# A change to a kernel

A Trainium2 kernel in raw Bass. Each change is traced through the code before it is run; then its result is given, and at the end why.

## The inputs

From the reference program:

~~~python
kernel_name = 'mk_conv_seq_d1_conv_nhwc256_f00ea6'
~~~

The reference program's inputs, by name, type and shape:

~~~text
x: float32 [16, 64, 64, 256]
L0_conv_qkv_w: float32 [256, 768]
L0_conv_qkv_b: float32 [768]
L0_conv_proj_w: float32 [256, 256]
L0_conv_proj_b: float32 [256]
L0_conv_n1_w: float32 [256]
L0_conv_n1_b: float32 [256]
L0_conv_n2_w: float32 [256]
L0_conv_n2_b: float32 [256]
L0_conv_mlp_w1: float32 [256, 512]
L0_conv_mlp_b1: float32 [512]
L0_conv_mlp_w2: float32 [512, 256]
L0_conv_mlp_b2: float32 [256]
~~~

## The kernel

This version passes the check below.

~~~python
from contextlib import ExitStack
import numpy as np
import concourse.bass as bass
from concourse import mybir
ALU = mybir.AluOpType
ACT = mybir.ActivationFunctionType
F32 = mybir.dt.float32
F16 = mybir.dt.float16
BF16 = mybir.dt.bfloat16
U32 = mybir.dt.uint32
AX = mybir.AxisListType
P = 128
IMAGES, SIDE, C = 16, 64, 256
HEADS = 8
HD = C // HEADS
HID = 2 * C
G = C // P
PAIRS = HEADS // 2
TS = 8
WIN = TS + 2
NK = WIN * WIN
NQ = TS * TS
TILES = SIDE // TS
BPI = SIDE // TS
BANDS = IMAGES * BPI
TOK = TS * SIDE
XROWS = WIN
XTOK = XROWS * SIDE
PITCH = SIDE + 2
PADTOK = XROWS * PITCH
HALF = TILES // 2 * NK
VW = 2 * HD + 1
MT = HID // P
WS = 16.0
INV = 1.0 / WS
M0 = 32
MASKED_Q, MASKED_K = -32768.0, 32768.0
KPAD = P - NK
SIGN, MAGNITUDE = 0x80000000, 0x7FFFFFFF
N_LOADS = 15 + 2 * PAIRS
N_ZERO = 22
V_BV, V_ALL = 1, 23
B_S, B_ST, B_V, B_AV = 3, 4, 6, 7
OT_COLS = slice(3 * P, 4 * P)
P_BANK = [1, 2]
X_BANK = [0, 1, 2]
OUT_BANK = [0, 0]
IN_BANK = [1, 2, 0, 1]
Q_BANK = [0, 1]
K_PARTS = [(0, 0), (1, 0), (0, 1), (1, 1)]
K_BANK = [2, 2, 0, 1]
def bfloat16_bits(a):
    return (np.ascontiguousarray(a, np.float32).view(np.uint32) >> 16).astype(np.uint16)
def constants():
    ident = np.eye(P, dtype=np.float32)
    marks = np.zeros((P, WIN, WIN), np.float32)
    for r in range(WIN):
        marks[r, r, :] = MASKED_K
        marks[WIN + r, :, r] = MASKED_K
    marks = marks.reshape(P, 1, NK)
    key_scores = np.repeat(marks, PAIRS, axis=1)
    key_probs = np.concatenate([key_scores, np.zeros((P, PAIRS, KPAD), np.float32)], axis=2)
    for p in range(PAIRS):
        key_probs[[M0 + p, M0 + PAIRS + p], p, :NK] = -1.0
    query = np.zeros((BPI, 2 * WIN, TILES, 2, TS, TS), np.float32)
    for b in range(BPI):
        for q in range(TS):
            first = min(max(TS * b + q - 1, 0), SIDE - 3)
            for r in range(WIN):
                if not first <= TS * b - 1 + r < first + 3:
                    query[b, r, :, :, q, :] = MASKED_Q
    for c in range(TILES):
        for q in range(TS):
            first = min(max(TS * c + q - 1, 0), SIDE - 3)
            for r in range(WIN):
                if not first <= TS * c - 1 + r < first + 3:
                    query[:, WIN + r, c, :, :, q] = MASKED_Q
    return {
        "ident": ident,
        "ident16": bfloat16_bits(np.eye(P)),
        "key_scores": bfloat16_bits(key_scores.reshape(P, PAIRS * NK)),
        "key_probs": bfloat16_bits(key_probs.reshape(P, PAIRS * P)),
        "query_mask": bfloat16_bits(query.reshape(BPI, 2 * WIN, TILES * P)),
    }
def build(nc, x, qkv_w, qkv_b, proj_w, proj_b, n1_w, n1_b, n2_w, n2_b, mlp_w1, mlp_b1, mlp_w2, mlp_b2,
          ident_c, ident16_c, key_scores_c, key_probs_c, query_mask_c, out):
    x_rows = x.rearrange("i r j c -> (i r j) c")
    out_rows = out.rearrange("i r j c -> (i r j) c")
    with ExitStack() as ctx:
        def sb(name, shape, dt):
            return ctx.enter_context(nc.sbuf_tensor(name, shape, dt))
        def sem(name):
            return ctx.enter_context(nc.semaphore(name))
        ps = ctx.enter_context(nc.psum_tensor("ps", [P, 8, 512], F32))
        ident = sb("ident", [P, P], F32)
        ident16 = sb("ident16", [P, P], BF16)
        key_scores = sb("key_scores", [P, PAIRS, NK], BF16)
        key_probs = sb("key_probs", [P, PAIRS, P], BF16)
        wqkv = sb("wqkv", [P, G, 3 * C], F32)
        wproj = sb("wproj", [P, 2, C], F32)
        w1 = sb("w1", [P, G, HID], F32)
        w2 = sb("w2", [P, MT, C], F32)
        wqkv_hi, wqkv_lo = sb("wqkv_hi", [P, G, 3 * C], F16), sb("wqkv_lo", [P, G, 3 * C], F16)
        wproj_hi, wproj_lo = sb("wproj_hi", [P, 2, C], F16), sb("wproj_lo", [P, 2, C], F16)
        w1_hi, w1_lo = sb("w1_hi", [P, G, HID], F16), sb("w1_lo", [P, G, HID], F16)
        w2_hi, w2_lo = sb("w2_hi", [P, MT, C], F16), sb("w2_lo", [P, MT, C], F16)
        n1w, n1b = sb("n1w", [P, G], F32), sb("n1b", [P, G], F32)
        n2w, n2b = sb("n2w", [P, G], F32), sb("n2b", [P, G], F32)
        bv_in, bv = sb("bv_in", [P, 2], F32), sb("bv", [P, 2], F32)
        b1_in, b1 = sb("b1_in", [P, MT], F32), sb("b1", [P, MT], F32)
        bqk_in, bqk = sb("bqk_in", [P, 2 * G], F32), sb("bqk", [P, 2 * G], F32)
        bp_in, bp = sb("bp_in", [P, G], F32), sb("bp", [P, G], F32)
        b2 = sb("b2", [P, C], F32)
        xin = [sb(f"xin{i}", [P, XTOK // P, C], F32) for i in range(2)]
        xT = [sb(f"xT{i}", [P, G, XROWS, PITCH], F32) for i in range(2)]
        a_hi = [sb(f"a_hi{i}", [P, G, TILES * NK + KPAD], F16) for i in range(2)]
        a_lo = [sb(f"a_lo{i}", [P, G, TILES * NK + KPAD], F16) for i in range(2)]
        k_hi = [sb(f"k_hi{i}", [P, G, TILES * NK + KPAD], F16) for i in range(2)]
        k_lo = [sb(f"k_lo{i}", [P, G, TILES * NK + KPAD], F16) for i in range(2)]
        q_hi = [sb(f"q_hi{i}", [P, G, TILES, 4, NQ], F16) for i in range(2)]
        q_lo = [sb(f"q_lo{i}", [P, G, TILES, 4, NQ], F16) for i in range(2)]
        qmask = [sb(f"qmask{i}", [P, TILES, P], BF16) for i in range(2)]
        o_hi = [sb(f"o_hi{i}", [P, 2, TOK], F16) for i in range(2)]
        o_lo = [sb(f"o_lo{i}", [P, 2, TOK], F16) for i in range(2)]
        v_hi = [sb(f"v_hi{i}", [P, PAIRS, VW], F16) for i in range(2)]
        v_lo = [sb(f"v_lo{i}", [P, PAIRS, VW], F16) for i in range(2)]
        prob = [sb(f"prob{i}", [P, 512], F32) for i in range(2)]
        p_hi = [sb(f"p_hi{i}", [P, 512], F16) for i in range(2)]
        p_lo = [sb(f"p_lo{i}", [P, 512], F16) for i in range(2)]
        max32 = [sb(f"max32{i}", [P, PAIRS], F32) for i in range(2)]
        maxima = [sb(f"maxima{i}", [P, P], BF16) for i in range(2)]
        recip = [sb(f"recip{i}", [P, PAIRS, 1], F32) for i in range(2)]
        o_norm = [sb(f"o_norm{i}", [P, PAIRS, HD], F32) for i in range(2)]
        ln1_s, ln1_u = sb("ln1_s", [P, G * PADTOK], F32), sb("ln1_u", [P, G * PADTOK], F32)
        ln2_s, ln2_u = sb("ln2_s", [P, G * TOK], F32), sb("ln2_u", [P, G * TOK], F32)
        h = [sb(f"h{i}", [P, G, TOK], F32) for i in range(2)]
        b_hi, b_lo = sb("b_hi", [P, G, TOK], F16), sb("b_lo", [P, G, TOK], F16)
        g32 = sb("g32", [P, MT, TOK], F32)
        g_hi, g_lo = sb("g_hi", [P, MT, TOK], F16), sb("g_lo", [P, MT, TOK], F16)
        y = [sb(f"y{i}", [P, 2, C], F32) for i in range(2)]
        wscaled = sb("wscaled", [P, G * 3 * C], F32)
        w_in = sem("w_in")
        x_in = [sem("x_in0"), sem("x_in1")]
        edge_in = sem("edge_in")
        mask_in = [sem("mask_in0"), sem("mask_in1")]
        y_out = [sem("y_out0"), sem("y_out1")]
        zeroed, setup_v, setup_pe = sem("zeroed"), sem("setup_v"), sem("setup_pe")
        pe_x, pe_q, pe_k, pe_proj, pe_m1, pe_m2 = (sem("pe_" + s) for s in ("x", "q", "k", "proj", "m1", "m2"))
        pe_s, pe_v, pe_max, pe_st, pe_av, pe_ot = (sem("pe_" + s) for s in ("s", "v", "max", "st", "av", "ot"))
        xT_ready, h_ready, abs1, abs2, sum1, sum2 = (sem("dve_" + s) for s in ("xT", "h", "abs1", "abs2", "sum1", "sum2"))
        asinh1, asinh2, a_hi_ready, b_hi_ready = (sem("dve_" + s) for s in ("asinh1", "asinh2", "a_hi", "b_hi"))
        q_lo_ready, k_lo_ready, g_hi_ready = (sem("dve_" + s) for s in ("q_lo", "k_lo", "g_hi"))
        max32_ready, max_hi_ready, max_ready = (sem("dve_" + s) for s in ("max32", "max_hi", "max"))
        v_lo_ready, maxrow_ready = sem("dve_v_lo"), sem("dve_maxrow")
        recip_ready, norm_ready, o_lo_ready = (sem("dve_" + s) for s in ("recip", "norm", "o_lo"))
        sq1, ln1a, root1, log1, sq2, ln2a, root2, log2 = (
            sem("act_" + s) for s in ("sq1", "ln1a", "root1", "log1", "sq2", "ln2a", "root2", "log2"))
        q_hi_ready, k_hi_ready, gelu_ready, y_ready = (sem("act_" + s) for s in ("q_hi", "k_hi", "gelu", "y"))
        v_hi_ready, prob_ready, p_hi_ready, o_hi_ready = (sem("act_" + s) for s in ("v_hi", "prob", "p_hi", "o_hi"))
        a_lo_ready, b_lo_ready, g_lo_ready, p_lo_ready = (sem("pool_" + s) for s in ("a_lo", "b_lo", "g_lo", "p_lo"))
        y_biased = sem("pool_y")
        block = ctx.enter_context(nc.Block())
        def flat(t):
            return t[:].rearrange("p g r c -> p (g r c)")
        def flat2(t):
            return t[:].rearrange("p g n -> p (g n)")
        def o_tile(o, c):
            return o[:].rearrange("p e (i c j) -> p e c i j", c=TILES, j=TS)[:, :, c % TILES]
        def ps_ot():
            return ps[:, B_AV, OT_COLS].rearrange("p (e i j) -> p e i j", e=2, j=TS)
        def exists(t, c):
            return not isinstance(t, int) or 0 <= TILES * t + c < TILES * BANDS
        def signals(t, per, n):
            return max(t * per + n, 0) if isinstance(t, int) else t * per + n
        def run(eng, step):
            step(-1, 1, False, True, False, False)
            step(0, 0, True, True, False, False)
            step(1, 1, True, True, True, False)
            with eng.Fori(0, (BANDS - 4) // 2) as i:
                step(i * 2 + 2, 0, True, True, True, True)
                step(i * 2 + 3, 1, True, True, True, True)
            step(BANDS - 2, 0, True, True, True, True)
            step(BANDS - 1, 1, True, False, True, True)
            step(BANDS, 0, False, False, True, True)
            step(BANDS + 1, 1, False, False, False, True)
        def window(t, g, c):
            return t[:, g, NK * c:NK * c + P]
        def keys(t, g, half):
            return t[:, g, half * HALF:(half + 1) * HALF]
        def by_window(t, g):
            return t[:, g, 0:TILES * NK].rearrange("p (c r j) -> p c r j", r=WIN, j=WIN)
        def in_windows(u, g):
            a = u[:, g * PADTOK:(g + 1) * PADTOK]
            return bass.AP(a.tensor, a.offset, [list(a.ap[0]), [TS, TILES], [PITCH, WIN], [1, WIN]])
        @block.sync
        def _(sp):
            loads = [
                (ident[:], ident_c), (ident16[:], ident16_c.bitcast(BF16)),
                (key_scores[:].rearrange("p a k -> p (a k)"), key_scores_c.bitcast(BF16)),
                (key_probs[:].rearrange("p a k -> p (a k)"), key_probs_c.bitcast(BF16)),
                (wqkv[:], qkv_w.rearrange("(g p) n -> p g n", p=P)),
                (w1[:], mlp_w1.rearrange("(g p) n -> p g n", p=P)),
                (w2[:], mlp_w2.rearrange("(m p) n -> p m n", p=P)),
                (n1w[:], n1_w.rearrange("(g p) -> p g", p=P)), (n1b[:], n1_b.rearrange("(g p) -> p g", p=P)),
                (n2w[:], n2_w.rearrange("(g p) -> p g", p=P)), (n2b[:], n2_b.rearrange("(g p) -> p g", p=P)),
                (b1_in[:], mlp_b1.rearrange("(m p) -> p m", p=P)),
                (bqk_in[:], qkv_b[0:2 * C].rearrange("(n p) -> p n", p=P)),
                (bp_in[:], proj_b.rearrange("(g p) -> p g", p=P)),
                (b2[:], bass.AP(mlp_b2.tensor, mlp_b2.offset, [[0, P], [1, C]])),
            ]
            wp = proj_w.rearrange("(p e d) n -> p d e n", p=PAIRS, e=2)
            bvp = qkv_b[2 * C:3 * C].rearrange("(p e d) -> p d e", p=PAIRS, e=2)
            for p in range(PAIRS):
                loads.append((wproj[HD * p:HD * p + HD], wp[p]))
                loads.append((bv_in[HD * p:HD * p + HD], bvp[p]))
            assert len(loads) == N_LOADS
            for to, of in loads:
                sp.dma_start(to, of, allow_slow_non_contiguous=True).then_inc(w_in, 16)
            def load_x(t, par):
                sp.dma_start(xin[par][:], x_rows[bass.ds(t * TOK - SIDE, XTOK)].rearrange("(k p) c -> p k c", p=P)
                             ).then_inc(x_in[par], 16)
            def load_edge_x(t, par):
                above = t == 0
                beyond = 0 if above else XROWS - 1
                tiles = slice(1, XTOK // P) if above else slice(0, XTOK // P - 1)
                beside = 1 if above else XROWS - 2
                edge = t * TOK if above else (t + 1) * TOK - SIDE
                for slot in (beyond, beside):
                    at = slot * SIDE
                    sp.dma_start(xin[par][at % P:at % P + SIDE, at // P, :], x_rows[edge:edge + SIDE]).then_inc(edge_in, 16)
                sp.wait_ge(edge_in, 32 if above else 64)
                first = t * TOK - SIDE + tiles.start * P
                sp.dma_start(xin[par][:, tiles, :], x_rows[first:first + 4 * P].rearrange("(k p) c -> p k c", p=P)
                             ).then_inc(x_in[par], 16)
            def load_mask(t, par, b):
                sp.dma_start(qmask[par][0:2 * WIN].rearrange("k c q -> k (c q)"), query_mask_c[b].bitcast(BF16)).then_inc(mask_in[par], 16)
            def store_y(t, par):
                for n in range(2):
                    sp.wait_ge(y_biased, signals(t, 2, n + 1))
                    dst = out_rows[bass.ds(t * TOK + n * 2 * P, 2 * P)]
                    sp.dma_start(dst.rearrange("(k p) c -> p k c", p=P), y[n][:]).then_inc(y_out[n], 16)
            sp.wait_ge(zeroed, N_ZERO)
            load_edge_x(0, 0)
            load_mask(0, 0, 0)
            load_x(1, 1)
            load_mask(1, 1, 1)
            def step(t, par, stores=True):
                sp.wait_ge(pe_x, signals(t, 3, 0))
                load_x(t + 1, 1 - par)
                sp.wait_ge(pe_st, signals(t, TILES, 0))
                load_mask(t + 1, 1 - par, (t + 1) % BPI)
                if stores:
                    store_y(t - 2, par)
            step(1, 1, False)
            with sp.Fori(0, (BANDS - 4) // 2) as i:
                step(i * 2 + 2, 0)
                step(i * 2 + 3, 1)
            sp.wait_ge(pe_x, signals(BANDS - 2, 3, 0))
            load_edge_x(BANDS - 1, 1)
            sp.wait_ge(pe_st, signals(BANDS - 2, TILES, 0))
            load_mask(BANDS - 1, 1, BPI - 1)
            for t in range(BANDS - 4, BANDS):
                store_y(t, t % 2)
            for n in range(2):
                sp.wait_ge(y_out[n], 16 * BANDS)
        def x_count(t, par):
            return (t // 2) * 16 + 16
        def mask_count(t, par):
            return (t // 2) * 16 + 16
        @block.tensor
        def _(pe):
            D = [ps[:, n, :] for n in range(3)]
            def mm(o, a, b, start=False, stop=False):
                return pe.matmul(o, a, b, start=start, stop=stop, skip_group_check=True)
            def three(o, a_parts, b_parts, start, stop):
                (ah, al), (bh, bl) = a_parts, b_parts
                mm(o, ah, bh, start=start)
                mm(o, ah, bl)
                return mm(o, al, bh, stop=stop)
            pe.wait_ge(w_in, 16 * N_LOADS)
            pe.wait_ge(zeroed, N_ZERO)
            for n in range(2 * G):
                for g in range(G):
                    mm(ps[:, 0, n:n + 1], wqkv[:, g, n * P:(n + 1) * P], n1b[:, g:g + 1],
                       start=(n == 0 and g == 0), stop=(g == 1))
            for e in range(2):
                for p in range(PAIRS):
                    for g in range(G):
                        a = 2 * C + (2 * p + e) * HD
                        mm(ps[HD * p:HD * p + HD, 1 + e, 0:1], wqkv[:, g, a:a + HD], n1b[:, g:g + 1],
                           start=(g == 0), stop=(g == 1))
            for m in range(MT):
                for g in range(G):
                    s = mm(ps[:, 3, m:m + 1], w1[:, g, m * P:(m + 1) * P], n2b[:, g:g + 1],
                           start=(m == 0 and g == 0), stop=(g == 1))
            s.then_inc(setup_pe, 1)
            pe.wait_ge(setup_v, V_BV)
            for g in range(G):
                for e in range(2):
                    s = mm(ps[:, 4, g:g + 1], wproj[:, e, g * P:(g + 1) * P], bv[:, e:e + 1],
                           start=(g == 0 and e == 0), stop=(e == 1))
            s.then_inc(setup_pe, 1)
            pe.wait_ge(setup_v, V_ALL)
            def x_transposes(t, par, post):
                pe.wait_ge(x_in[par], x_count(t, par))
                for n in range(3):
                    if n == 0:
                        pe.wait_ge(y_ready, signals(t - 3, 2, 1))
                    elif post:
                        pe.wait_ge(h_ready, signals(t - 2, 2, n))
                    else:
                        pe.wait_ge(k_lo_ready, signals(t - 1, 4, 4 if n == 1 else 2))
                    for k, g in [(k, n) for k in range(4)] if n < 2 else [(4, g) for g in range(G)]:
                        at = (k if n < 2 else g) * P
                        s = pe.transpose(D[X_BANK[n]][:, at:at + P], xin[par][:, k, g * P:(g + 1) * P], ident[:])
                    s.then_inc(pe_x, 1)
            def q_product(t, par, g):
                pe.wait_ge(a_hi_ready, signals(t, G, G))
                pe.wait_ge(a_lo_ready, signals(t, G, G))
                pe.wait_ge(gelu_ready, signals(t - 2, MT, 3 + g))
                for kg in range(G):
                    ws = [w[:, kg, g * P:(g + 1) * P] for w in (wqkv_hi, wqkv_lo)]
                    tok = [by_window(a[par], kg)[:, :, 1:1 + TS, 1:1 + TS] for a in (a_hi, a_lo)]
                    s = three(D[Q_BANK[g]], ws, tok, kg == 0, kg == G - 1)
                s.then_inc(pe_q, 1)
            def k_product(t, par, n):
                pe.wait_ge(a_hi_ready, signals(t, G, G))
                pe.wait_ge(a_lo_ready, signals(t, G, G))
                if n == 0:
                    pe.wait_ge(gelu_ready, signals(t - 2, MT, 2))
                elif n == 1:
                    pe.wait_ge(k_lo_ready, signals(t, 4, 1))
                else:
                    pe.wait_ge(q_lo_ready, signals(t, HEADS, 4 * (n - 1)))
                g, half = K_PARTS[n]
                o = D[K_BANK[n]][:, 0:HALF]
                for kg in range(G):
                    ws = [w[:, kg, C + g * P:C + (g + 1) * P] for w in (wqkv_hi, wqkv_lo)]
                    s = three(o, ws, [keys(a[par], kg, half) for a in (a_hi, a_lo)], kg == 0, kg == G - 1)
                s.then_inc(pe_k, 1)
            def projection(t, par):
                pe.wait_ge(o_hi_ready, signals(t, TILES, TILES))
                pe.wait_ge(o_lo_ready, signals(t, TILES, TILES))
                for g in range(G):
                    if not isinstance(t, int) or t < BANDS - 1:
                        pe.wait_ge(k_lo_ready, signals(t + 1, 4, 2 if g else 4))
                    o = D[P_BANK[g]]
                    for e in range(2):
                        s = three(o, [w[:, e, g * P:(g + 1) * P] for w in (wproj_hi, wproj_lo)],
                                  [o_[par][:, e, :] for o_ in (o_hi, o_lo)], e == 0, e == 1)
                    s.then_inc(pe_proj, 1)
            def mlp_in(t, m, pre):
                if m == 3:
                    pe.wait_ge(gelu_ready, signals(t, MT, 1))
                elif m == 2:
                    pe.wait_ge(y_ready, signals(t - 1, 2, 2))
                elif pre:
                    pe.wait_ge(xT_ready, signals(t + 2, 3, 2 + m))
                for g in range(G):
                    pe.wait_ge(b_hi_ready, signals(t, 1, 1))
                    pe.wait_ge(b_lo_ready, signals(t, G, g + 1))
                    s = three(D[IN_BANK[m]], [w[:, g, m * P:(m + 1) * P] for w in (w1_hi, w1_lo)],
                              [b[:, g, :] for b in (b_hi, b_lo)], g == 0, g == G - 1)
                s.then_inc(pe_m1, 1)
            def mlp_out(t, par, n, k, pre, post):
                if n == 1 and k == 0:
                    if pre:
                        pe.wait_ge(xT_ready, signals(t + 3, 3, 1))
                    else:
                        pe.wait_ge(y_ready, signals(t, 2, 1))
                elif k == 0:
                    pe.wait_ge(k_lo_ready, signals(t + 2 if pre else BANDS - 1, 4, 3))
                pe.wait_ge(g_hi_ready, signals(t, MT, MT))
                pe.wait_ge(g_lo_ready, signals(t, MT, MT))
                tok = slice((2 * n + k) * P, (2 * n + k + 1) * P)
                o = D[OUT_BANK[n]][:, k * C:(k + 1) * C]
                for g in range(G):
                    pe.matmul(o[:, g * P:(g + 1) * P], h[par][:, g, tok], ident[:], start=(k == 0 and g == 0),
                              stop=False, is_transpose=True, skip_group_check=True)
                for m in range(MT):
                    s = three(o, [g_[:, m, tok] for g_ in (g_hi, g_lo)], [w[:, m, :] for w in (w2_hi, w2_lo)],
                              False, m == MT - 1)
                s.then_inc(pe_m2, 1)
            def scores(t, par, c):
                pe.wait_ge(maxrow_ready, signals(t, TILES, c))
                if c == 0:
                    pe.wait_ge(mask_in[par], mask_count(t, par))
                    pe.wait_ge(k_lo_ready, signals(t, 4, 2))
                    pe.wait_ge(q_lo_ready, signals(t, HEADS, HEADS))
                if c == 3:
                    pe.wait_ge(k_lo_ready, signals(t, 4, 4))
                mm(ps[:, B_S, 0:PAIRS * NK], qmask[par][:, c, :], key_scores[:].rearrange("p a k -> p (a k)"), start=True)
                for p in range(PAIRS):
                    g = p // 2
                    s = mm(ps[:, B_S, p * NK:(p + 1) * NK],
                           q_hi[par][:, g, c, 2 * (p % 2):2 * (p % 2) + 2, :].rearrange("p h q -> p (h q)"),
                           k_hi[par][:, g, NK * c:NK * (c + 1)], stop=True)
                s.then_inc(pe_s, 1)
            def values(t, par, c):
                pe.wait_ge(v_lo_ready, signals(t, TILES, c))
                for g in range(G):
                    s = three(ps[:, B_V, 0:C], [window(a[par], g, c) for a in (a_hi, a_lo)],
                              [w[:, g, 2 * C:3 * C] for w in (wqkv_hi, wqkv_lo)], g == 0, g == G - 1)
                s.then_inc(pe_v, 1)
            def scores_t(t, par, c):
                if exists(t, c - 2):
                    pe.wait_ge(p_hi_ready, signals(t, TILES, c - 1))
                for g in range(G):
                    o = ps[:, B_ST + c % 2, g * 256:(g + 1) * 256]
                    three(o, [window(k[par], g, c) for k in (k_hi, k_lo)],
                          [q[par][:, g, c].rearrange("p h q -> p (h q)") for q in (q_hi, q_lo)], g == 0, False)
            def max_rows(t, c):
                pe.wait_ge(max_ready, signals(t, TILES, c + 1))
                pe.transpose(ps[:, B_S, PAIRS * NK:PAIRS * NK + P // 2].bitcast(BF16), maxima[c % 2][:], ident16[:]).then_inc(pe_max, 1)
            def mask_t(t, par, c):
                pe.wait_ge(maxrow_ready, signals(t, TILES, c + 1))
                for p in range(PAIRS):
                    s = mm(ps[:, B_ST + c % 2, p * P:(p + 1) * P], key_probs[:, p, :], qmask[par][:, c, :], stop=True)
                s.then_inc(pe_st, 1)
            def weighted(t, c):
                pe.wait_ge(p_lo_ready, signals(t, TILES, c + 1))
                pe.wait_ge(v_lo_ready, signals(t, TILES, c + 1))
                if exists(t, c - 1):
                    pe.wait_ge(o_lo_ready, signals(t, TILES, c))
                b = c % 2
                for p in range(PAIRS):
                    o = ps[:, B_AV, p * VW:(p + 1) * VW]
                    ph, pl = (q[b][0:NK, p * P:(p + 1) * P] for q in (p_hi, p_lo))
                    s = three(o, (ph, pl), (v_hi[b][0:NK, p, :], v_lo[b][0:NK, p, :]), p == 0, True)
                s.then_inc(pe_av, 1)
            def turn(t, c):
                pe.wait_ge(norm_ready, signals(t, TILES, c + 1))
                pe.transpose(ps[:, B_AV, OT_COLS], o_norm[c % 2][:].rearrange("p a d -> p (a d)"), ident[:]
                             ).then_inc(pe_ot, 1)
            def step(t, par, att, pre, post, fin):
                new = old = 1 - par
                for c in range(TILES):
                    ahead = (t, par, c + 1) if c + 1 < TILES else (t + 1, new, 0)
                    more = att if c + 1 < TILES else pre
                    if att:
                        mask_t(t, par, c)
                    if c + 1 < TILES and more:
                        scores(*ahead)
                    if exists(t, c - 2):
                        turn(t, c - 2)
                    if att:
                        values(t, par, c)
                    if c + 1 == TILES and more:
                        k_product(t + 1, new, 2)
                        scores(*ahead)
                        k_product(t + 1, new, 3)
                    if c in (0, 1) and fin:
                        mlp_out(t - 2, par, 0, c, pre, post)
                    if c == 1 and post:
                        projection(t - 1, old)
                    if c == 1 and pre:
                        x_transposes(t + 1, new, post)
                    if c in (2, 3) and fin:
                        mlp_out(t - 2, par, 1, c - 2, pre, post)
                    if c == 4 and post:
                        for m in range(MT):
                            mlp_in(t - 1, m, pre)
                    if c == 5 and pre:
                        k_product(t + 1, new, 0)
                        q_product(t + 1, new, 0)
                    if c == 6 and pre:
                        q_product(t + 1, new, 1)
                        k_product(t + 1, new, 1)
                    if c + 1 < TILES and more:
                        max_rows(ahead[0], ahead[2])
                    if exists(t, c - 1):
                        weighted(t, c - 1)
                    if c + 1 == TILES and more:
                        max_rows(ahead[0], ahead[2])
                    if more:
                        scores_t(*ahead)
            run(pe, step)
        @block.vector
        def _(v):
            def zero(ap, value=0.0):
                v.memset(ap, value).then_inc(zeroed, 1)
            for t_ in (*q_hi, *q_lo):
                zero(t_[:].rearrange("p g c h q -> p (g c h q)").bitcast(U32), 0)
            for t_ in qmask:
                zero(t_[:].rearrange("p c q -> p (c q)").bitcast(U32), 0)
            for t_ in xT:
                zero(flat(t_))
            for t_ in maxima:
                zero(t_[:])
            for t_ in v_lo:
                zero(t_[:].rearrange("p a w -> p (a w)"))
            for t_ in v_hi:
                zero(t_[:].rearrange("p a w -> p (a w)"), 1.0)
            for t_ in (*a_hi, *a_lo, *k_hi, *k_lo):
                zero(t_[:, :, TILES * NK:])
            v.wait_ge(zeroed, N_ZERO)
            v.wait_ge(w_in, 16 * N_LOADS)
            count = [0]
            def link(ins):
                count[0] += 1
                ins.then_inc(setup_v, 1)
                v.wait_ge(setup_v, count[0])
            v.wait_ge(setup_pe, 1)
            link(v.tensor_tensor(bv[:], bv_in[:], ps[:, 1:3, 0], ALU.add))
            assert count[0] == V_BV
            link(v.tensor_tensor(b1[:], b1_in[:], ps[:, 3, 0:MT], ALU.add))
            def split(hi, lo, src, parts, n):
                for cols, rowf, f in parts:
                    d = wscaled[:, cols]
                    if rowf is None:
                        link(v.tensor_scalar(d, src[:, cols], f, None, ALU.mult))
                    else:
                        link(v.tensor_scalar(d, src[:, cols], rowf, f, ALU.mult, ALU.mult))
                link(v.tensor_copy(hi, wscaled[:, 0:n]))
                link(v.tensor_tensor(lo, wscaled[:, 0:n], hi, ALU.subtract))
            parts = []
            for g in range(G):
                a = g * 3 * C
                parts.append((slice(a, a + C), n1w[:, g:g + 1], WS * HD ** -0.5))
                parts.append((slice(a + C, a + 3 * C), n1w[:, g:g + 1], WS))
            split(flat2(wqkv_hi), flat2(wqkv_lo), flat2(wqkv), parts, G * 3 * C)
            split(flat2(wproj_hi), flat2(wproj_lo), flat2(wproj), [(slice(0, 2 * C), None, WS)], 2 * C)
            split(flat2(w1_hi), flat2(w1_lo), flat2(w1),
                  [(slice(g * HID, (g + 1) * HID), n2w[:, g:g + 1], WS) for g in range(G)], G * HID)
            split(flat2(w2_hi), flat2(w2_lo), flat2(w2), [(slice(0, MT * C), None, WS)], MT * C)
            link(v.tensor_tensor(bqk[:], bqk_in[:], ps[:, 0, 0:2 * G], ALU.add))
            link(v.tensor_scalar(bqk[:, 0:G], bqk[:, 0:G], WS * HD ** -0.5, None, ALU.mult))
            link(v.tensor_scalar(bqk[:, G:2 * G], bqk[:, G:2 * G], WS, None, ALU.mult))
            v.wait_ge(setup_pe, 2)
            link(v.tensor_tensor(bp[:], bp_in[:], ps[:, 4, 0:G], ALU.add))
            link(v.tensor_scalar(bp[:], bp[:], WS, None, ALU.mult))
            assert count[0] == V_ALL, count[0]
            def h_from_projection(t, par):
                v.wait_ge(pe_m2, signals(t - 1, 4, 0))
                for g in range(G):
                    v.wait_ge(pe_proj, signals(t, 2, g + 1))
                    v.scalar_tensor_tensor(
                        out=h[par][:, g, :].rearrange("p (i j) -> p i j", j=SIDE),
                        in0=ps[:, P_BANK[g], :].rearrange("p (i j) -> p i j", j=SIDE), scalar=bp[:, g:g + 1],
                        in1=xT[par][:, g, 1:1 + TS, 1:1 + SIDE], op0=ALU.add, op1=ALU.add).then_inc(h_ready, 1)
            def magnitude(out, of, s):
                v.tensor_single_scalar(out.bitcast(U32), of.bitcast(U32), MAGNITUDE, ALU.bitwise_and).then_inc(s, 1)
            def with_sign(out, sign_of, log, s):
                v.scalar_tensor_tensor(out=out.bitcast(U32), in0=sign_of.bitcast(U32), scalar=SIGN, in1=log.bitcast(U32),
                                       op0=ALU.bitwise_and, op1=ALU.bitwise_or).then_inc(s, 1)
            def x_from_transposes(t, par, part):
                v.wait_ge(h_ready, signals(t - 2, 2, 2))
                v.wait_ge(pe_x, signals(t, 3, part + 1))
                if part < 2:
                    v.tensor_scalar(xT[par][:, part, 0:TS, 1:1 + SIDE],
                                    ps[:, X_BANK[part], :].rearrange("p (i j) -> p i j", j=SIDE), WS, None, ALU.mult).then_inc(xT_ready, 1)
                else:
                    v.tensor_scalar(xT[par][:, :, TS:XROWS, 1:1 + SIDE],
                                    ps[:, X_BANK[2], 0:G * P].rearrange("p (g i j) -> p g i j", g=G, j=SIDE),
                                    WS, None, ALU.mult).then_inc(xT_ready, 1)
            def q_low(t, par, g, heads=range(4)):
                for n in heads:
                    v.wait_ge(q_hi_ready, signals(t, HEADS, 4 * g + n + 1))
                    r = slice(HD * n, HD * n + HD)
                    v.scalar_tensor_tensor(
                        out=q_lo[par][r, g, :, n, :], in0=ps[r, Q_BANK[g], :].rearrange("p (c q) -> p c q", q=NQ),
                        scalar=bqk[r, g:g + 1], in1=q_hi[par][r, g, :, n, :],
                        op0=ALU.add, op1=ALU.subtract).then_inc(q_lo_ready, 1)
            def k_low(t, par, n):
                g, half = K_PARTS[n]
                v.wait_ge(k_hi_ready, signals(t, 4, n + 1))
                v.scalar_tensor_tensor(
                    out=keys(k_lo[par], g, half), in0=ps[:, K_BANK[n], 0:HALF], scalar=bqk[:, G + g:G + g + 1],
                    in1=keys(k_hi[par], g, half), op0=ALU.add, op1=ALU.subtract).then_inc(k_lo_ready, 1)
            def tile_maximum(t, c):
                b = c % 2
                v.wait_ge(pe_s, signals(t, TILES, c + 1))
                v.tensor_reduce(max32[b][:], ps[:, B_S, 0:PAIRS * NK].rearrange("p (a k) -> p a k", k=NK),
                                AX.X, ALU.max).then_inc(max32_ready, 1)
                v.wait_ge(max32_ready, signals(t, TILES, c + 1))
                v.tensor_copy(maxima[b][:, M0:M0 + PAIRS], max32[b][:]).then_inc(max_hi_ready, 1)
                v.wait_ge(max_hi_ready, signals(t, TILES, c + 1))
                v.tensor_tensor(maxima[b][:, M0 + PAIRS:M0 + 2 * PAIRS], max32[b][:], maxima[b][:, M0:M0 + PAIRS],
                                ALU.subtract).then_inc(max_ready, 1)
            def v_low(t, c):
                v.wait_ge(v_hi_ready, signals(t, TILES, c + 1))
                b = c % 2
                v.scalar_tensor_tensor(
                    out=v_lo[b][0:NK, :, 0:2 * HD], in0=ps[0:NK, B_V, 0:C].rearrange("p (a d) -> p a d", d=2 * HD),
                    scalar=INV, in1=v_hi[b][0:NK, :, 0:2 * HD], op0=ALU.mult, op1=ALU.subtract).then_inc(v_lo_ready, 1)
            def maxima_to_mask(t, par, c):
                v.wait_ge(pe_max, signals(t, TILES, c + 1))
                r = slice(M0, M0 + 2 * PAIRS)
                v.tensor_copy(qmask[par][r, c, :],
                              ps[r, B_S, PAIRS * NK:PAIRS * NK + P // 2].bitcast(BF16)).then_inc(maxrow_ready, 1)
            def o_low(t, par, c):
                v.wait_ge(o_hi_ready, signals(t, TILES, c + 1))
                v.tensor_tensor(o_tile(o_lo[par], c), ps_ot(), o_tile(o_hi[par], c), ALU.subtract).then_inc(o_lo_ready, 1)
            def normalise(t, c):
                b = c % 2
                av = ps[:, B_AV, 0:PAIRS * VW].rearrange("p (a w) -> p a w", w=VW)
                v.wait_ge(pe_av, signals(t, TILES, c + 1))
                v.reciprocal(recip[b][:], av[:, :, 2 * HD:VW]).then_inc(recip_ready, 1)
                v.wait_ge(recip_ready, signals(t, TILES, c + 1))
                for e in range(2):
                    r = slice(NQ * e, NQ * e + NQ)
                    s = v.tensor_tensor(o_norm[b][r], av[r, :, HD * e:HD * e + HD],
                                        recip[b][r].to_broadcast([NQ, PAIRS, HD]), ALU.mult)
                s.then_inc(norm_ready, 1)
            def g_high(t, m):
                v.wait_ge(pe_m2, signals(t, 4, 0))
                v.wait_ge(gelu_ready, signals(t, MT, m + 1))
                v.tensor_copy(g_hi[:, m, :], g32[:, m, :]).then_inc(g_hi_ready, 1)
            def step(t, par, att, pre, post, fin):
                new = old = 1 - par
                for c in range(TILES):
                    ahead = (t, par, c + 1) if c + 1 < TILES else (t + 1, new, 0)
                    more = att if c + 1 < TILES else pre
                    if c + 1 < TILES and more:
                        tile_maximum(ahead[0], ahead[2])
                    if c in (5, 6) and post:
                        for m in (0, 1, 2) if c == 5 else (3,):
                            g_high(t - 1, m)
                    if c == 3 and post:
                        v.wait_ge(log2, signals(t - 1, 1, 1))
                        with_sign(ln2_u[:], flat2(h[old]), ln2_s[:], asinh2)
                    if exists(t, c - 2):
                        o_low(t, par if c >= 2 else old, c - 2)
                    if c == 3 and post:
                        v.wait_ge(asinh2, signals(t - 1, 1, 1))
                        v.wait_ge(pe_m1, signals(t - 1, MT, 0))
                        v.tensor_copy(flat2(b_hi), ln2_u[:]).then_inc(b_hi_ready, 1)
                    if att:
                        v_low(t, c)
                    if c + 1 == TILES and more:
                        tile_maximum(ahead[0], ahead[2])
                        k_low(t + 1, new, 2)
                    if c == 1 and post:
                        h_from_projection(t - 1, old)
                    if c == 1 and pre:
                        x_from_transposes(t + 1, new, 0)
                    if c == 2 and post:
                        v.wait_ge(abs2, signals(t - 1, 1, 1))
                        v.wait_ge(root2, signals(t - 1, 1, 1))
                        v.scalar_tensor_tensor(out=ln2_u[:], in0=ln2_u[:], scalar=INV, in1=ln2_s[:],
                                               op0=ALU.mult, op1=ALU.add).then_inc(sum2, 1)
                    if c == 4 and pre:
                        v.wait_ge(log1, signals(t + 1, 1, 1))
                        with_sign(ln1_u[:], flat(xT[new]), ln1_s[:], asinh1)
                        v.wait_ge(asinh1, signals(t + 1, 1, 1))
                        for g in range(G):
                            v.tensor_copy(by_window(a_hi[new], g), in_windows(ln1_u, g)).then_inc(a_hi_ready, 1)
                    if c == 5 and pre:
                        k_low(t + 1, new, 0)
                    if c == 6 and pre:
                        q_low(t + 1, new, 1, (0,))
                    if more:
                        maxima_to_mask(ahead[0], ahead[1], ahead[2])
                    if exists(t, c - 1):
                        normalise(t, c - 1)
                    if c == 1 and pre:
                        x_from_transposes(t + 1, new, 1)
                        x_from_transposes(t + 1, new, 2)
                    if c == 1 and post:
                        v.wait_ge(h_ready, signals(t - 1, 2, 2))
                        v.wait_ge(b_lo_ready, signals(t - 1, G, 0))
                        magnitude(ln2_u[:], flat2(h[old]), abs2)
                    if c == 2 and pre:
                        v.wait_ge(xT_ready, signals(t + 1, 3, 3))
                        v.wait_ge(a_lo_ready, signals(t + 1, G, 0))
                        magnitude(ln1_u[:], flat(xT[new]), abs1)
                    if c == 3 and pre:
                        v.wait_ge(abs1, signals(t + 1, 1, 1))
                        v.wait_ge(root1, signals(t + 1, 1, 1))
                        v.scalar_tensor_tensor(out=ln1_u[:], in0=ln1_u[:], scalar=INV, in1=ln1_s[:],
                                               op0=ALU.mult, op1=ALU.add).then_inc(sum1, 1)
                    if c == 5 and pre:
                        q_low(t + 1, new, 0)
                    if c == 6 and pre:
                        q_low(t + 1, new, 1, (1, 2, 3))
                        k_low(t + 1, new, 1)
                    if c == 7 and pre:
                        k_low(t + 1, new, 3)
            run(v, step)
        @block.scalar
        def _(act):
            act.wait_ge(zeroed, N_ZERO)
            act.wait_ge(setup_v, V_ALL)
            log_exp_set, gelu_set = "natural_log_exp_and_others", "gelu_and_others"
            act.preload_act_table_set(log_exp_set)
            def root(s, ln, rt, t):
                act.wait_ge(ln, signals(t, 1, 1))
                act.activation(s, s, ACT.Exp, scale=0.5).then_inc(rt, 1)
            def q_high(t, par, g):
                act.wait_ge(pe_q, signals(t, 2, g + 1))
                for n in range(4):
                    r = slice(HD * n, HD * n + HD)
                    act.activation(q_hi[par][r, g, :, n, :], ps[r, Q_BANK[g], :].rearrange("p (c q) -> p c q", q=NQ),
                                   ACT.Identity, bias=bqk[r, g:g + 1]).then_inc(q_hi_ready, 1)
            def k_high(t, par, n):
                g, half = K_PARTS[n]
                act.wait_ge(pe_k, signals(t, 4, n + 1))
                act.activation(keys(k_hi[par], g, half), ps[:, K_BANK[n], 0:HALF],
                               ACT.Identity, bias=bqk[:, G + g:G + g + 1]).then_inc(k_hi_ready, 1)
            def result(t, n):
                act.wait_ge(pe_m2, signals(t, 4, 2 * n + 2))
                act.wait_ge(y_out[n], signals(t, 16, 0))
                act.activation(flat2(y[n]), ps[:, OUT_BANK[n], :], ACT.Copy, scale=INV).then_inc(y_ready, 1)
            def v_high(t, c):
                act.wait_ge(pe_v, signals(t, TILES, c + 1))
                if exists(t, c - 2):
                    act.wait_ge(pe_av, signals(t, TILES, c - 1))
                act.activation(v_hi[c % 2][0:NK, :, 0:2 * HD], ps[0:NK, B_V, 0:C].rearrange("p (a d) -> p a d", d=2 * HD),
                               ACT.Copy, scale=INV).then_inc(v_hi_ready, 1)
            def o_high(t, par, c):
                act.wait_ge(pe_ot, signals(t, TILES, c + 1))
                if c == 0:
                    act.wait_ge(pe_proj, signals(t - 1, 2, 0))
                act.activation(o_tile(o_hi[par], c), ps_ot(), ACT.Copy).then_inc(o_hi_ready, 1)
            def probabilities(t, c):
                b = c % 2
                act.wait_ge(pe_st, signals(t, TILES, c + 1))
                if exists(t, c - 2):
                    act.wait_ge(p_lo_ready, signals(t, TILES, c - 1))
                act.activation(prob[b][0:NK], ps[0:NK, B_ST + b, :], ACT.Exp, scale=INV * INV).then_inc(prob_ready, 1)
                act.activation(p_hi[b][0:NK], ps[0:NK, B_ST + b, :], ACT.Exp, scale=INV * INV).then_inc(p_hi_ready, 1)
            def gelus(t):
                act.preload_act_table_set(gelu_set)
                act.wait_ge(g_lo_ready, signals(t, MT, 0))
                for m in range(MT):
                    act.wait_ge(pe_m1, signals(t, MT, m + 1))
                    act.activation(g32[:, m, :], ps[:, IN_BANK[m], :], ACT.Gelu, bias=b1[:, m:m + 1],
                                   scale=INV).then_inc(gelu_ready, 1)
                act.preload_act_table_set(log_exp_set)
            def step(t, par, att, pre, post, fin):
                new = old = 1 - par
                for c in range(TILES):
                    if att:
                        probabilities(t, c)
                    if exists(t, c - 2):
                        o_high(t, par if c >= 2 else old, c - 2)
                    if att:
                        v_high(t, c)
                    if c == 1 and fin:
                        result(t - 2, 0)
                    if c == 4 and fin:
                        result(t - 2, 1)
                    if c == 1 and post:
                        act.wait_ge(h_ready, signals(t - 1, 2, 2))
                        act.wait_ge(asinh2, signals(t - 1, 1, 0))
                        act.activation(ln2_s[:], flat2(h[old]), ACT.Square, scale=INV).then_inc(sq2, 1)
                        act.wait_ge(sq2, signals(t - 1, 1, 1))
                        act.activation(ln2_s[:], ln2_s[:], ACT.Ln, bias=1.0).then_inc(ln2a, 1)
                    if c == 2 and post:
                        root(ln2_s[:], ln2a, root2, t - 1)
                    if c == 2 and pre:
                        act.wait_ge(xT_ready, signals(t + 1, 3, 3))
                        act.wait_ge(asinh1, signals(t + 1, 1, 0))
                        act.activation(ln1_s[:], flat(xT[new]), ACT.Square, scale=INV).then_inc(sq1, 1)
                    if c == 2 and post:
                        act.wait_ge(sum2, signals(t - 1, 1, 1))
                        act.activation(ln2_s[:], ln2_u[:], ACT.Ln).then_inc(log2, 1)
                    if c == 3 and pre:
                        act.wait_ge(sq1, signals(t + 1, 1, 1))
                        act.activation(ln1_s[:], ln1_s[:], ACT.Ln, bias=1.0).then_inc(ln1a, 1)
                    if c == 3 and pre:
                        root(ln1_s[:], ln1a, root1, t + 1)
                    if c == 4 and pre:
                        act.wait_ge(sum1, signals(t + 1, 1, 1))
                        act.activation(ln1_s[:], ln1_u[:], ACT.Ln).then_inc(log1, 1)
                    if c == 4 and post:
                        gelus(t - 1)
                    if c == 5 and pre:
                        k_high(t + 1, new, 0)
                        q_high(t + 1, new, 0)
                    if c == 6 and pre:
                        q_high(t + 1, new, 1)
                        k_high(t + 1, new, 1)
                    if c == 7 and pre:
                        k_high(t + 1, new, 2)
                        k_high(t + 1, new, 3)
            run(act, step)
        @block.gpsimd
        def _(pool):
            def p_low(t, c):
                pool.wait_ge(p_hi_ready, signals(t, TILES, c + 1))
                if exists(t, c - 2):
                    pool.wait_ge(pe_av, signals(t, TILES, c - 1))
                b = c % 2
                pool.tensor_tensor(p_lo[b][0:NK], prob[b][0:NK], p_hi[b][0:NK], ALU.subtract).then_inc(p_lo_ready, 1)
            def g_low(t, m):
                pool.wait_ge(g_hi_ready, signals(t, MT, m + 1))
                pool.tensor_tensor(g_lo[:, m, :], g32[:, m, :], g_hi[:, m, :], ALU.subtract).then_inc(g_lo_ready, 1)
            def bias_y(t, n):
                pool.wait_ge(y_ready, signals(t, 2, n + 1))
                pool.tensor_tensor(y[n][:], y[n][:], b2[:].rearrange("p (a c) -> p a c", a=1).to_broadcast([P, 2, C]),
                                   ALU.add).then_inc(y_biased, 1)
            def step(t, par, att, pre, post, fin):
                new = 1 - par
                for c in range(TILES):
                    if att:
                        p_low(t, c)
                    if c == 1 and fin:
                        bias_y(t - 2, 0)
                    if c == 5 and fin:
                        bias_y(t - 2, 1)
                    if c == 3 and post:
                        pool.wait_ge(b_hi_ready, signals(t - 1, 1, 1))
                        for g in range(G):
                            pool.tensor_tensor(b_lo[:, g, :], ln2_u[:, g * TOK:(g + 1) * TOK], b_hi[:, g, :],
                                               ALU.subtract).then_inc(b_lo_ready, 1)
                    if c == 4 and pre:
                        for g in range(G):
                            pool.wait_ge(a_hi_ready, signals(t + 1, G, g + 1))
                            pool.tensor_tensor(by_window(a_lo[new], g), in_windows(ln1_u, g), by_window(a_hi[new], g),
                                               ALU.subtract).then_inc(a_lo_ready, 1)
                    if c == 5 and post:
                        g_low(t - 1, 0)
                    if c == 6 and post:
                        g_low(t - 1, 1)
                        g_low(t - 1, 2)
                    if c == 7 and post:
                        g_low(t - 1, 3)
            run(pool, step)
_INS = ["x", "qkv_w", "qkv_b", "proj_w", "proj_b", "n1_w", "n1_b", "n2_w", "n2_b", "mlp_w1", "mlp_b1", "mlp_w2", "mlp_b2"]
def kernel(**inputs):
    import concourse.bacc as _bacc
    from concourse.bass_utils import run_bass_kernel_spmd as _run
    nc = _bacc.Bacc("TRN2", target_bir_lowering=False, num_devices=1)
    arrays, args = {}, []
    given = [(n, np.ascontiguousarray(inputs[n if n == "x" else "L0_conv_" + n])) for n in _INS]
    for name, a in given + list(constants().items()):
        arrays[f"in_{name}_dram"] = a
        args.append(nc.dram_tensor(f"in_{name}_dram", a.shape, mybir.dt.from_np(a.dtype), kind="ExternalInput").ap())
    args.append(nc.dram_tensor("out_dram", (IMAGES, SIDE, SIDE, C), F32, kind="ExternalOutput").ap())
    build(nc, *args)
    r = _run(nc, [arrays], core_ids=[0])
    return r.results[0]["out_dram"]
~~~

## The check

Each version is built for the chip and then run in the instruction-level simulator with its race detector on. The run must end, and the outputs must be finite and agree with the reference within bounds. A version can fail by a data race, a semaphore race, a deadlock, NaN or inf, wrong values, a read of memory that it has not written, or a refusal by the build. The simulator fills memory that was never written with NaN and refuses most reads of bytes that still belong to an earlier tile. The race detector takes semaphore waits and drains, with what follows from them, as order. Queue order serves between TensorE's matmuls and transposes, except in the row-tile case below; on another engine it does not order a compute instruction's write after an earlier compute instruction's read, whatever the distance. It also counts as data races, when nothing orders them, two engines on one PSUM bank and 32-partition quadrant, reads included; two matmuls from different row tiles of one tiling mode into one bank and quadrant; and two Pool instructions in which different Q7 cores both read or both write the same 16 partitions, the cores being counted from each operand's start partition. A wait on an engine's compute instruction covers its earlier compute instructions. Most reads of SBUF or PSUM bytes last written under another tensor's name are refused, padding included.

## Change 1, to the kernel above

~~~diff
--- before.py
+++ after.py
@@ -613,8 +613,8 @@
                     more = att if c + 1 < TILES else pre
                     if c + 1 < TILES and more:
                         tile_maximum(ahead[0], ahead[2])
-                    if c in (5, 6) and post:
-                        for m in (0, 1, 2) if c == 5 else (3,):
+                    if c == 5 and post:
+                        for m in range(3):
                             g_high(t - 1, m)
                     if c == 3 and post:
                         v.wait_ge(log2, signals(t - 1, 1, 1))
@@ -625,10 +625,13 @@
                         v.wait_ge(asinh2, signals(t - 1, 1, 1))
                         v.wait_ge(pe_m1, signals(t - 1, MT, 0))
                         v.tensor_copy(flat2(b_hi), ln2_u[:]).then_inc(b_hi_ready, 1)
-                    if att:
+                    if att and c not in (2, 6):
                         v_low(t, c)
                     if c + 1 == TILES and more:
                         tile_maximum(ahead[0], ahead[2])
+                    if c + 1 == TILES and post:
+                        g_high(t - 1, 3)
+                    if c + 1 == TILES and more:
                         k_low(t + 1, new, 2)
                     if c == 1 and post:
                         h_from_projection(t - 1, old)
@@ -653,6 +656,8 @@
                         maxima_to_mask(ahead[0], ahead[1], ahead[2])
                     if exists(t, c - 1):
                         normalise(t, c - 1)
+                    if att and c in (2, 6):
+                        v_low(t, c)
                     if c == 1 and pre:
                         x_from_transposes(t + 1, new, 1)
                         x_from_transposes(t + 1, new, 2)
@@ -660,7 +665,7 @@
                         v.wait_ge(h_ready, signals(t - 1, 2, 2))
                         v.wait_ge(b_lo_ready, signals(t - 1, G, 0))
                         magnitude(ln2_u[:], flat2(h[old]), abs2)
-                    if c == 2 and pre:
+                    if c == 3 and pre:
                         v.wait_ge(xT_ready, signals(t + 1, 3, 3))
                         v.wait_ge(a_lo_ready, signals(t + 1, G, 0))
                         magnitude(ln1_u[:], flat(xT[new]), abs1)
@@ -734,6 +739,8 @@
                         probabilities(t, c)
                     if exists(t, c - 2):
                         o_high(t, par if c >= 2 else old, c - 2)
+                    if c == 2 and post:
+                        root(ln2_s[:], ln2a, root2, t - 1)
                     if att:
                         v_high(t, c)
                     if c == 1 and fin:
@@ -746,8 +753,6 @@
                         act.activation(ln2_s[:], flat2(h[old]), ACT.Square, scale=INV).then_inc(sq2, 1)
                         act.wait_ge(sq2, signals(t - 1, 1, 1))
                         act.activation(ln2_s[:], ln2_s[:], ACT.Ln, bias=1.0).then_inc(ln2a, 1)
-                    if c == 2 and post:
-                        root(ln2_s[:], ln2a, root2, t - 1)
                     if c == 2 and pre:
                         act.wait_ge(xT_ready, signals(t + 1, 3, 3))
                         act.wait_ge(asinh1, signals(t + 1, 1, 0))
~~~

### Trace

1. The hunks, in order.
- Vector `g_high(t - 1, 3)` leaves the top of c=6 (g32, g_hi, `g_hi_ready`); slots 0 to 2 stay at c=5.
- Vector `v_low(t, c)` leaves its usual place for c=2 and c=6 (PSUM bank 6, v_hi, v_lo, `v_lo_ready`).
- `g_high(t - 1, 3)` reappears at c=7, between `tile_maximum` and `k_low(t + 1, new, 2)`.
- `v_low` for c=2 and c=6 reappears after `normalise(t, c - 1)`.
- Vector `magnitude(ln1_u[:], ..., abs1)` with its two waits moves from c=2 to c=3 (ln1_u, xT, `abs1`).
- Scalar `root(ln2_s[:], ln2a, root2, t - 1)` at c=2 moves ahead of `v_high(t, 2)` (ln2_s, `root2`).

2. Counts of `g_high`. Each `post` step gives m=0,1,2 at c=5 and m=3 at c=7: four increments in ascending m, as `g_low` expects with `signals(t, MT, m + 1)`. The `post` flag is true in steps 1 to 64 plus BANDS (128 bands, t-1 from 0 on), and the c=7 call depends on `post` alone, not on `more`. In `step(BANDS, 0, False, False, True, True)` the `tile_maximum` is skipped and `g_high(127, 3)` still runs. The "64" above is wrong: BANDS is 16*8 = 128, so `post` runs for t=1 to t=128, 128 calls. The count closes.

3. Can late `g_high(3)` deadlock? Before it on Vector at c=7 stand `o_low(t, 5)`, `v_low(t, 7)` and `tile_maximum(t+1, 0)`, which waits `pe_s` of (t+1, 0). On TensorE at c=7 the path to that score is `mask_t`, `turn(t, 5)`, `values(t, 7)`, `k_product(t+1, 2)`, `scores(t+1, 0)`. `values(t, 7)` needs `v_lo_ready` 8t+7, met by `v_low(t, 6)` at the end of Vector's c=6. `k_product` 2 needs `q_lo_ready` 8(t+1)+4, from c=5. The score needs all eight q_lo and two k_lo, from c=6. None needs g_hi slot 3.

4. Who waits for slot 3? Pool `g_low(t - 1, 3)` at c=7 stands after `p_low(t, 7)`; Pool then blocks until Vector's c=7 call. TensorE's `weighted(t, 6)` needs `p_lo_ready` 8t+7, given by Pool at c=6, so it is not behind that block. `mlp_out(t-1, ...)` waits g_hi and g_lo only in step t+1 at c=0. The c=7 path to `k_low` 2 needs `k_high` 2, which needs only `k_product` 2. No cycle.

5. Memory of slot 3. The write of g_hi[3] must follow reads by TensorE `mlp_out(t-2)` and by Pool `g_low(t-2, 3)`. `v.wait_ge(pe_m2, signals(t, 4, 0))` with t-1 gives 4(t-1), all of `mlp_out(t-2)`, which itself waited for `g_lo_ready`. The read of g32[3] must precede the next `gelus`: that waits `g_lo_ready`, which follows `g_hi_ready`. Closed.

6. Late `v_low` at c=2. Vector now runs `tile_maximum(t, 3)`, `o_low(t, 0)`, the `sum2` op, `maxima_to_mask(t, 3)`, `normalise(t, 1)`, `v_low(t, 2)`. `normalise(t, 1)` waits `pe_av` 8t+2, so `weighted(t, 1)`, which needs `v_lo_ready` 8t+2 (tiles 0 and 1), not tile 2. `max_rows(t, 3)` needs `max_ready`, and `values(t, 2)` needs v_lo 8t+2. All precede the moved call, so TensorE reaches `weighted(t, 1)`. At c=3 `values(t, 3)` waits 8t+3, which `v_low(t, 2)` supplies; nothing Vector awaits before it lies at TensorE c=3.

7. At c=6 the same shape: `normalise(t, 5)` needs `weighted(t, 5)`, which needs v_lo 8t+6, tile 5. Before it Vector runs `q_low(t+1, new, 1, (0,))`, waiting for `q_high` 1 on Scalar, which stands after `v_high(t, 6)`. That waits `pe_v` 8t+7, from `values(t, 6)` needing v_lo 8t+6. `v_high` also waits `pe_av` 8t+5, tile 4, given at TensorE c=5. `k_product(t+1, 1)` needs k_lo 1 from c=5. Progress holds.

8. Does a late `v_low` lose a buffer? v_hi[0] and v_lo[0] for tile 2 are refilled at tile 4; `v_high(t, 4)` waits `pe_av` 8t+3, so `weighted(t, 2)`, which waited for `v_lo_ready` 8t+3. Bank 6 is rewritten by `values(t, 3)` only after that count, and Scalar's next read of bank 6 needs `pe_v` after that. `v_low` itself waits `v_hi_ready`, so Scalar's read of the bank has ended. The prior reader of v_lo[0], `weighted(t, 0)`, is behind the `pe_av` that `normalise` awaited. No PSUM collision as the Trainium skill describes it.

9. The removed early `v_hi_ready` wait also ordered Vector after `values(t, 2)` and earlier Scalar work. Which c=2 operations leaned on it? The `sum2` op waits `abs2` and `root2` itself. `maxima_to_mask(t, 3)` waits `pe_max`, later in TensorE order than `values(t, 2)`; its qmask columns and bank 3 are used by TensorE alone besides. `normalise(t, 1)` waits `pe_av`. For recip[1] at tile 1, the old Vector read is tile 7 of the previous band; its `norm_ready` was awaited by `turn`, earlier on TensorE than this `weighted`. At c=6 `q_low` waits `q_hi_ready`, later than v_high on Scalar. Nothing leaned on it.

10. Late magnitude on ln1_u. Last uses: `a_hi` copies on Vector, Pool's a_lo subtraction, Scalar's Ln into `log1`. Queue order does not order Vector's write after its own read, but `a_lo_ready` at 2(t+1) covers the Pool reads, and Pool waited `a_hi_ready`; `log1` was awaited before the earlier `with_sign`. The waits moved along with the call. At c=3 the new place precedes `v.wait_ge(abs1, signals(t + 1, 1, 1))` in the text, so Vector does not wait for its own later increment. t=-1 works too: `pre` is true and the a_lo count is 0.

11. Did the c=2 `xT_ready` self-wait or `a_lo_ready` wait order anything between the two places? Those operations are at c=3: `tile_maximum(t, 4)`, `with_sign` on ln2, `o_low(t, 1)`, the b_hi copy, `v_low(t, 3)`, `maxima_to_mask`, `normalise(t, 2)`. For max32[0], the tile 2 reader signalled `max_ready`, TensorE waited, and `maxima_to_mask(t, 2)` waited `pe_max`. `with_sign` waits `log2`, behind `sum2`; Pool reads of ln2_u were covered by `b_lo_ready` before `abs2`; h was covered by `h_ready` at c=1. The b_hi copy waits `pe_m1`, behind b_lo. `normalise(t, 2)` waits `pe_av`, after `turn(t, 0)`. xT[new] is first read at c=3, after the moved `xT_ready` wait. Closed.

12. Early `root`. It waits `ln2a`, produced by Scalar at c=1, so the in-place Exp on ln2_s is ordered after Ln. Vector reads ln2_s only after `root2`. The earlier square waited `asinh2`, covering Vector's older reads. Exp and Ln share `log_exp_set`, and `gelus` restores it at c=4. `root` waits on nothing after `v_high`, so no cycle arises; `log2` still waits `sum2`, whose `root2` now comes sooner.

13. No operand, shape or arithmetic changed, so values and legality stay. The riskiest move is `v_low` behind `normalise`, which would close a cycle if `weighted(t, c - 1)` needed tile c; `pe.wait_ge(v_lo_ready, signals(t, TILES, c + 1))` called with c-1 asks only for tile c-1. The forecast is a pass.

Verdict before the run: it passes the check (chance of passing: 94 in 100).

### Result

The version passed the check.

## Why change 1 passed

A near version deadlocked:

~~~text
DeadlockException: Deadlock detected!
simulate(): machine quiescent with 23 timeline(s) still parked — deadlock:
  core 0 I-3861: parked on SemWait { wait: SyncWait { sync_type: semaphore, id: 119, ant_name: Some("pe_max"), wait_mode: sem_ge_imm, wait_value: Some(3), wait_reg: None }, receive_overhead_ns: 7 }
  core 0 I-395: parked on SemWait { wait: SyncWait { sync_type: semaphore, id: 134, ant_name: Some("dve_k_lo"), wait_mode: sem_ge_imm, wait_value: Some(4), wait_reg: None }, receive_overhead_ns: 29 }
[cut]
~~~

From that version to this one:

~~~diff
--- before.py
+++ after.py
@@ -632,4 +632,5 @@
                     if c + 1 == TILES and post:
                         g_high(t - 1, 3)
+                    if c + 1 == TILES and more:
                         k_low(t + 1, new, 2)
                     if c == 1 and post:
~~~

The change cuts the old c=7 `more` block in two, putting `g_high(t - 1, 3)` under `post`. What keeps it right is the reopened guard `if c + 1 == TILES and more:` before `k_low(t + 1, new, 2)`. At c=7 `more` is `pre`, and the flags differ: `step(-1, 1, False, True, False, False)` and `step(0, 0, True, True, False, False)` have `pre` true and `post` false.

The near version lacks only that line, so `k_low` falls under `post` and is skipped in step -1. Band 0 then gets `k_low` 0, 1 and 3: `k_lo_ready` reaches 3. In step 0 at c=1, `x_transposes(1, ...)` with n=1 waits `signals(t - 1, 4, 4)`, which is 4. That is likely I-395, parked on `dve_k_lo` at 4. It stands before `max_rows(0, 2)`, so `pe_max` stops at 2, and Vector's `maxima_to_mask(0, 2)` waits for 3: likely I-3861. The message prints the values, not the source lines. The rule, from the code: a wait needs every counted increment. In the passing version all four `k_low` calls run wherever `pre` is true. The near version on a chip: not run.

The trace in hindsight. Steps 2, 3 and 4 decided it for slot 3, but no step counted `k_lo_ready` or tested the new `more` guard on `k_low`, the place the near version breaks.

Step 2 corrected its own 64 to 128.
Step 4, "needs only `k_product` 2": Scalar's queue first passes `probabilities(t, 7)`, which waits `pe_st` 8t+8 and `p_lo_ready` 8t+6, and `v_high(t, 7)`. Its "only in step t+1 at c=0" is too narrow: `mlp_out` repeats those waits at c=1, 2 and 3 of that step, and c=0 is only the first.
Step 9, "used by TensorE alone besides": `load_mask` also writes those qmask columns, in rows 0 to 19; Vector writes rows 32 to 39.
Step 11, "`xT[new]` is first read at c=3": Scalar's Square reads it at c=2, behind its own `xT_ready` wait.

The pass settles the deadlock doubts of steps 3, 4, 6 and 7 for the simulator. No step rested on left-out lines.

To carry over. When a conditional block is split to insert a call under another flag, check which guard each later statement falls under and recount its semaphore for the steps in which the flags differ, here steps -1 and 0 (`pre` alone) and BANDS - 1 and BANDS (`post` alone).
